# A change to a kernel

A Trainium2 kernel in raw Bass. Each change is traced through the code before it is run; then its result is given, and at the end why.

## The inputs

From the reference program:

~~~python
kernel_name = 'mk_conv_seq_d2_conv_nchw128_r4_8f1e76'
~~~

The reference program's inputs, by name, type and shape:

~~~text
x: float32 [8, 32, 32, 32]
L0_conv_ln1_g: float32 [32]
L0_conv_ln1_b: float32 [32]
L0_conv_scale: float32 [1]
L0_conv_q1: float32 [32, 32, 1, 1]
L0_conv_q3: float32 [32, 32, 3, 3]
L0_conv_k1: float32 [32, 32, 1, 1]
L0_conv_k3: float32 [32, 32, 3, 3]
L0_conv_v1: float32 [32, 32, 1, 1]
L0_conv_v3: float32 [32, 32, 3, 3]
L0_conv_o_w: float32 [32, 32, 1, 1]
L0_conv_ln2_g: float32 [32]
L0_conv_ln2_b: float32 [32]
L0_conv_g1: float32 [64, 32, 1, 1]
L0_conv_g3: float32 [64, 64, 3, 3]
L0_conv_i1: float32 [64, 32, 1, 1]
L0_conv_i3: float32 [64, 64, 3, 3]
L0_conv_r1: float32 [32, 64, 1, 1]
L1_conv_conv1_w: float32 [32, 32, 3, 3]
L1_conv_conv1_b: float32 [32]
L1_conv_conv2_w: float32 [32, 32, 3, 3]
L1_conv_conv2_b: float32 [32]
L1_conv_mask_w: float32 [32, 32, 3, 3]
L1_conv_mask_b: float32 [32]
L1_conv_q_w: float32 [32, 32, 1, 1]
L1_conv_q_b: float32 [32]
L1_conv_k_w: float32 [32, 32, 1, 1]
L1_conv_k_b: float32 [32]
L1_conv_v_w: float32 [32, 32, 1, 1]
L1_conv_v_b: float32 [32]
~~~

## The kernel

This version passes the check below. Parts that the changes do not touch are left out, as marked.

~~~python
from contextlib import ExitStack
import concourse.bass as bass
from concourse import mybir
F32 = mybir.dt.float32
BF16 = mybir.dt.bfloat16
ALU = mybir.AluOpType
ACT = mybir.ActivationFunctionType
AX = mybir.AxisListType
P = 128
B, C, H, W = 8, 32, 32, 32
PAIRS = B // 2
R = P // C
RH = H // R
BLK = RH * W
HH = H // 2
PW = W + 2
D = 4
EC = 64
EPS = 1e-5
SLOPE = 0.2
BANK = 512
HALF = HH * W
TH, TW = 4, 8
KH, KW = TH + 2, TW + 2
KEYS = KH * KW
TA, TB = HH // TH, W // TW
UNITS = TA * TB
UPB = UNITS // 2
KSLOT = 64
K_EQ, K_HEAD, K_SELJ, K_AVG, K_ID, K_WIN = 0, 32, 160, 164, 292, 420
K_END = K_WIN + UPB * KEYS
V_BC1, V_BC2, V_BM, V_BQ, V_BK, V_BV, V_SCALE, V_LN, V_OW = 0, 1, 2, 3, 4, 5, 6, 7, 7 + 4 * W
V_END = V_OW + D * C
WD = W // D
SLOTS = D + 3
HD = HH * WD
I_MEAN, I_SHIFT, I_MOMENT, I_WAIT, I_BLOCK_VAR, I_VAR, I_RSTD, I_CENTER, I_BIAS = range(9)
S_CONV, S_ACT = 0, BLK
class Signal:
    def __init__(self, sem, per_pair):
        self.sem, self.per_pair = sem, per_pair
    def at(self, pair, k):
        return pair * self.per_pair + k
    def done(self, pair):
        return self.at(pair, self.per_pair)
def wait_done(engine, signal, pair):
    if pair >= 0:
        engine.wait_ge(signal.sem, signal.done(pair))
def build(nc, x, shape_consts, vectors, w1_qkv, w3_qkv, w1_gi, w3_gi, conv_w, l1_qkv, r1_t, out):
    with ExitStack() as ctx:
        def sb(name, shape, dt=F32):
            return ctx.enter_context(nc.sbuf_tensor(name, shape, dt))
        def two(name, shape):
            return [sb(f"{name}_{n}", shape) for n in range(2)]
        def sem(name):
            return ctx.enter_context(nc.semaphore(name))
        def signal(name, per_pair=1):
            return Signal(sem(name), per_pair)
        ps = ctx.enter_context(nc.psum_tensor("ps", [P, 8, BANK], F32))
        kc = sb("kc", [P, K_END])
        vec = sb("vec", [P, V_END])
        w1a = sb("w1a", [C, 3 * C])
        w3a = sb("w3a", [C, 3, 3, 3 * C])
        w1b = sb("w1b", [EC, 2 * C])
        w3b = sb("w3b", [EC, 3, 2, 3 * EC])
        w_conv = sb("w_conv", [P, 3, 3, 3, C])
        w_ref = sb("w_ref", [P, 3, 3, 2, C])
        w_qk = sb("w_qk", [P, 3, 2, 2, C])
        w_v = sb("w_v", [P, 3, C])
        w_gi = sb("w_gi", [P, 3, 3, 2, EC])
        w_bd = sb("w_bd", [P, 3, P])
        w_r1 = sb("w_r1", [P, 2, C])
        ident_bf = sb("ident_bf", [P, P], BF16)
        win_bf = sb("win_bf", [P, UPB * KEYS], BF16)
        inv_scale = sb("inv_scale", [P, 1])
        half_bm = sb("half_bm", [P, 1])
# ... lines 77 to 98 left out
        act_s = two("act_s", [P, 2, RH + 2, PW])
# ... lines 100 to 102 left out
        msk = two("msk", [P, HALF])
# ... lines 104 to 111 left out
        wsm = two("wsm", [P, 3, UNITS])
        out1 = two("out1", [P, HALF])
        pv = sb("pv", [P, HALF])
        out_s = two("out_s", [P, HALF])
        s_consts, s_vec = sem("shape_consts_loaded"), sem("vectors_loaded")
        s_w, s_wb, s_diag = sem("qkv_weights_loaded"), sem("gate_weights_loaded"), sem("other_weights_loaded")
        s_zero_bd, s_zero = sem("weights_cleared"), sem("borders_cleared")
        s_half, s_pad = sem("neg_half_set"), sem("ln1_borders_cleared")
        s_fold, s_wready = sem("folds_in_psum"), sem("constants_prepared")
        s_wgi, s_wref = sem("gate_weights_prepared"), sem("refine_weights_prepared")
        s_x, s_out = [[sem(f"{t}_{p}") for p in range(PAIRS)] for t in ("x_loaded", "out_stored")]
        g_ln = [[signal(f"ln{n + 1}_steps_{p}", (8, 6)[n]) for p in range(PAIRS)] for n in range(2)]
        g_sq = [signal("ln1_squares"), signal("ln2_squares")]
        g_gain = [signal("ln1_gain"), signal("ln2_gain")]
        g_rs = [signal("ln1_rstd"), signal("ln2_rstd")]
        g_pl = {e: signal(f"ln1_planes_{e}", 2) for e in ("dve", "act")}
        s_ln1 = [sem(f"ln1_planes_{p}") for p in range(PAIRS)]
        g_qkt, g_qkt_sb = signal("qkt_in_psum", 2), signal("qkt_in_sbuf", 2)
        g_v4, g_v4_sb = signal("v4_in_psum"), signal("v4_in_sbuf")
        g_gram, g_rep = signal("gram_in_psum"), signal("scores_by_head")
        g_score, g_pexp = signal("score_steps", 11), signal("head_exp")
        g_y, g_x1 = signal("attn_out_in_psum"), signal("x1_done")
        g_edge2 = signal("ln2_edges")
        g_i, g_gelu, g_gi = signal("gate_info_in_psum", 4), signal("gelu_done", 4), signal("gated", 4)
        g_r1, g_x2, g_x2e = signal("r1_in_psum"), signal("x2_done"), signal("x2_edges")
        g_c1, g_in, g_avg = signal("conv1_in_psum"), signal("inorm_steps", 8), signal("inorm_averages", 2)
        g_inr, g_hn, g_lr = signal("inorm_rstd_and_bias", 2), signal("conv1_normalised"), signal("lrelu_done")
        g_up, g_down = signal("strip_rows_above"), signal("strip_rows_below")
        g_rf, g_th, g_o1 = signal("refine_in_psum"), signal("tanh_done"), signal("out1_in_sbuf", 2)
        g_xm, g_xme = signal("masked_steps", 2), signal("masked_edges")
        g_q, g_k, g_v = signal("q_in_psum"), signal("k_in_psum"), signal("v_in_psum", 2)
        g_q_sb, g_k_sb, g_v_sb = signal("q_in_sbuf"), signal("k_in_sbuf", 2), signal("v_in_sbuf", 2)
        g_xw = signal("key_windows")
        g_s, g_sm, g_we = signal("sims_in_psum", 2), signal("window_softmax_steps", 10), signal("window_exp", 2)
        g_t, g_t_sb = signal("probs_t_in_psum", 2), signal("probs_t_in_sbuf", 2)
        g_pv, g_pv_sb = signal("window_out_in_psum"), signal("window_out_in_sbuf")
        g_res, g_fin = signal("residual_steps", 3), signal("final_steps", 2)
        block = ctx.enter_context(nc.Block())
        LAST = PAIRS - 1
        def back_bank(pair):
            return 0 if pair == LAST - 1 else 4
        def flat(t):
            return t.rearrange("p y x -> p (y x)")
        def rows32(g):
            return slice(C * g, C * g + C)
        def interior(t):
            return t[:, 1:1 + HH, 1:1 + W]
        def image_rows(t):
            return t.rearrange("p (y x) -> p y x", x=W)
        def half_planes(pair, s, g):
            at = (1 + HH * (g % 2)) * WD
            return sh_ln1[pair % 2][rows32(s), :, g // 2, at:at + HD]
        def half_slots(pair, s, g):
            return ln1_out[pair % 2][rows32(g), s:s + D, :]
        def x_half(t, pair, g):
            i, h = g // 2, g % 2
            return t[pair, 2 * h * C:2 * h * C + 2 * C, BLK * i:BLK * i + BLK].rearrange("(r c) m -> c r m", r=2)
        def edge_copies(copy, t):
            for g in (0, 2):
                copy(t[rows32(g), HH + 1, :], t[rows32(g + 1), 1, :])
                ins = copy(t[rows32(g + 1), 0, :], t[rows32(g), HH, :])
            return ins
        W_QKV, W_OTHER, W_GI = 3, 7, 3
        Z_BD = 4
        BORDERS = 23
        @block.sync
        def _(sp):
            def load(pair, groups):
                for g in groups:
                    sp.dma_start(x_in[rows32(g), pair, :].rearrange("p (r m) -> p r m", r=2), x_half(x, pair, g))\
                      .then_inc(s_x[pair], 16)
            def ln1_planes(pair):
                wait_done(sp, g_ln[0][pair], 0)
                wait_done(sp, g_v4, pair - 2)
                for g in range(R):
                    for s in range(R):
                        sp.dma_start(half_planes(pair, s, g), half_slots(pair, s, g)).then_inc(s_ln1[pair], 16)
            def store(pair):
                wait_done(sp, g_fin, pair)
                for g in range(R):
                    sp.dma_start(x_half(out, pair, g), out_s[pair % 2][rows32(g), :].rearrange("p (r m) -> p r m", r=2))\
                      .then_inc(s_out[pair], 16)
            load(0, (0, 1))
            sp.dma_start(vec[:, :], vectors).then_inc(s_vec, 16)
            sp.dma_start(w1b[:, :], w1_gi).then_inc(s_wb, 16)
            sp.dma_start(w3b[:, :, :, :], w3_gi).then_inc(s_wb, 16)
# ... lines 198 to 200 left out
            for r in range(R):
                sp.dma_start(w_bd[rows32(r), :, rows32(r)], l1_qkv).then_inc(s_diag, 16)
            sp.wait_ge(s_pad, 4)
            wait_done(sp, g_ln[0][0], 0)
            for g in (2, 3):
                sp.dma_start(half_planes(0, 1, g), half_slots(0, 1, g)).then_inc(s_ln1[0], 16)
            for h in range(2):
                sp.dma_start(w_r1[EC * h:EC * h + EC, h, :], r1_t).then_inc(s_diag, 16)
            for r in range(R):
                for dx in range(3):
                    sp.dma_start(w_conv[rows32(r), dx, :, :, :], conv_w[C * dx:C * dx + C]).then_inc(s_diag, 16)
            load(3, range(R))
            ln1_planes(2)
# ... lines 214 to 219 left out
        def _(pool):
            def border(t):
                nc.gpsimd.memset(t[:, 0:HH + 2:HH + 1, :], 0.0).then_inc(s_zero, 1)
                nc.gpsimd.memset(t[:, 1:1 + HH, 0:PW:PW - 1], 0.0).then_inc(s_zero, 1)
            def rstd(n, pair):
                g = g_ln[n][pair]
                t = ln_s[n][pair % 2]
                pool.wait_ge(g.sem, g.at(0, 4))
                nc.gpsimd.tensor_tensor(t[:, 3, :], t[:, 2, :], neg_half[:, :], ALU.pow)\
                  .then_inc(g_rs[n].sem, 1)
            def inorm_rstd(pair):
                v = inorm_v[pair % 2]
                pool.wait_ge(g_in.sem, g_in.at(pair, 8))
                nc.gpsimd.tensor_tensor(v[:, I_RSTD, :], v[:, I_VAR, :], neg_half[:, 0:2], ALU.pow)\
                  .then_inc(g_inr.sem, 1)
                pool.wait_ge(g_inr.sem, g_inr.at(pair, 1))
                nc.gpsimd.tensor_tensor(v[:, I_BIAS, :], v[:, I_CENTER, :], v[:, I_RSTD, :], ALU.mult)\
                  .then_inc(g_inr.sem, 1)
            def residual(pair):
                n, g = pair % 2, g_res
                pool.wait_ge(g_xm.sem, g_xm.at(pair, 1))
                wait_done(pool, g_fin, pair - 2)
                nc.gpsimd.tensor_tensor(omm[n][:, :], ones[:, :], msk[n][:, :], ALU.subtract).then_inc(g.sem, 1)
                wait_done(pool, g_o1, pair)
                if pair >= 2:
                    pool.wait_ge(s_out[pair - 2], 64)
                nc.gpsimd.tensor_tensor(out_s[n][:, :], msk[n][:, :], out1[n][:, :], ALU.mult).then_inc(g.sem, 1)
                wait_done(pool, g_x2, pair)
                pool.wait_ge(g.sem, g.at(pair, 2))
                t = image_rows(out_s[n][:, :])
                nc.gpsimd.tensor_tensor(t, t, interior(x2[pair]), ALU.add).then_inc(g.sem, 1)
            def final(pair):
                n, g = pair % 2, g_fin
                wait_done(pool, g_res, pair)
                wait_done(pool, g_pv_sb, pair)
                nc.gpsimd.tensor_tensor(pv[:, :], pv[:, :], omm[n][:, :], ALU.mult).then_inc(g.sem, 1)
                pool.wait_ge(g.sem, g.at(pair, 1))
                nc.gpsimd.tensor_tensor(out_s[n][:, :], out_s[n][:, :], pv[:, :], ALU.add).then_inc(g.sem, 1)
            nc.gpsimd.memset(neg_half[:, :], -0.5).then_inc(s_half, 1)
            for t in sh_ln1:
                for at in (0, (H + 1) * WD):
                    nc.gpsimd.memset(t[:, :, :, at:at + WD].rearrange("p d i m -> p (d i) m"), 0.0).then_inc(s_pad, 1)
            pool.wait_ge(s_half, 1)
            rstd(0, 0)
            rstd(0, 1)
            for n in range(2):
                border(ln2_out[n])
            nc.gpsimd.memset(ones[:, :], 1.0).then_inc(s_zero, 1)
            for n in range(2):
                border(xm[n])
            for t in x2:
                border(t)
            for n in range(2):
                for i in range(2):
                    nc.gpsimd.memset(act_s[n][:, i, 0:RH + 2:RH + 1, :], 0.0).then_inc(s_zero, 1)
                nc.gpsimd.memset(hn[n][:, :, :, 0:PW:PW - 1].rearrange("p i y x -> p (i y) x"), 0.0).then_inc(s_zero, 1)
            for n in range(2):
                nc.gpsimd.memset(prob[n][:, :, KEYS:KSLOT], 0.0).then_inc(s_zero, 1)
            rstd(0, 2)
            rstd(0, 3)
            rstd(1, 0)
            pool.wait_ge(s_diag, 16 * (R + 2 + 3 * R))
            for dx in range(3):
                nc.gpsimd.tensor_copy(w_ref[:, dx, :, :, :].rearrange("p y k o -> p k y o"), w_conv[:, dx, 1:3, :, :])\
                  .then_inc(s_wref, 1)
            pool.wait_ge(s_zero, BORDERS + 2)
            rstd(1, 1)
            inorm_rstd(0)
            rstd(1, 2)
            residual(0)
            final(0)
            inorm_rstd(1)
            rstd(1, 3)
            residual(1)
# ... lines 294 to 300 left out
        def _(act):
# ... lines 302 to 307 left out
            def copy(o, i):
                return nc.scalar.activation(o, i, ACT.Copy)
            def load_exp_table():
                nc.scalar.activation(table_in[:, :], neg_half[:, 0:1], ACT.Exp)
            def squares(n, pair):
                g = g_ln[n][pair]
                act.wait_ge(g.sem, g.at(0, 2))
                nc.scalar.activation(ln_q[n][pair % 2][:, :, :], ln_c[n][pair % 2][:, :, :], ACT.Square).then_inc(g_sq[n].sem, 1)
            def gate_weights():
                act.wait_ge(s_fold, 2)
                for s in range(3):
                    gi_f = ps[:, 4 + s, 0:6 * EC].rearrange("p (m y o) -> p m y o", m=2, o=EC)
                    copy(w_gi[:, :, s, :, :].rearrange("p y m o -> p m y o"), gi_f).then_inc(s_wgi, 1)
            def ln1_planes(pair, i):
                wait_done(act, g_ln[0][pair], 0)
                todo = [(s, g) for g in (2 * i, 2 * i + 1) for s in (1, 2)]
                for s, g in todo if pair else [t for t in todo if t not in ((1, 0), (1, 2), (1, 3))]:
                    ins = copy(half_planes(pair, s, g), half_slots(pair, s, g))
                ins.then_inc(g_pl["act"].sem, 1)
            def qk_t_evac(pair, i):
                act.wait_ge(g_qkt.sem, g_qkt.at(pair, i + 1))
                wait_done(act, g_gram, pair - 2)
                copy(qk_t[pair % 2][:, i, :], ps[:, i, :]).then_inc(g_qkt_sb.sem, 1)
            def v4_evac(pair):
                wait_done(act, g_v4, pair)
                wait_done(act, g_y, pair - 2)
                copy(v4[pair % 2][:, :, :].rearrange("p i m -> p (i m)"), ps[:, 2, :]).then_inc(g_v4_sb.sem, 1)
            def head_exp(pair):
                act.wait_ge(g_score.sem, g_score.at(pair, 5))
                nc.scalar.activation(sm[:, 2, :], sm[:, 1, :], ACT.Exp).then_inc(g_pexp.sem, 1)
            def ln2_edges(pair):
                wait_done(act, g_ln[1][pair], 0)
                edge_copies(copy, ln2_out[pair % 2]).then_inc(g_edge2.sem, 1)
            def gelu(pair, g):
                act.wait_ge(g_i.sem, g_i.at(pair, g + 1))
                wait_done(act, g_gi, pair - 1)
                nc.scalar.activation(gate[EC:P, g, :], ps[0:EC, g, :], ACT.Gelu).then_inc(g_gelu.sem, 1)
            def gelus(pair):
                for g in range(R):
                    gelu(pair, g)
            def x2_edges(pair):
                wait_done(act, g_x2, pair)
                edge_copies(copy, x2[pair]).then_inc(g_x2e.sem, 1)
            def inorm_apply(pair):
                n, b = pair % 2, back_bank(pair)
                wait_done(act, g_inr, pair)
                wait_done(act, g_lr, pair - 2)
                for i in range(2):
                    ins = nc.scalar.activation(hn[n][:, i, :, 1:1 + W], image_rows(ps[:, b + i, 0:BLK]), ACT.Identity,
                                               bias=inorm_v[n][:, I_BIAS, i:i + 1],
                                               scale=inorm_v[n][:, I_RSTD, i:i + 1])
                ins.then_inc(g_hn.sem, 1)
            def rows_above(pair):
                t = act_s[pair % 2]
                wait_done(act, g_lr, pair)
                for r in range(1, R):
                    ins = copy(t[rows32(r), :, 0, :], t[rows32(r - 1), :, RH, :])
                ins.then_inc(g_up.sem, 1)
            def refined(pair, k, g):
                b, at = back_bank(pair) + 2 * (g % 2), EC * (g // 2) + C * k
                return ps[at:at + C, b:b + 2, S_CONV:S_CONV + BLK]
            def tanh_mask(pair):
                wait_done(act, g_rf, pair)
                wait_done(act, g_res, pair - 2)
                for g in range(R):
                    at = EC * (g // 2) + C
                    ins = nc.scalar.activation(msk[pair % 2][rows32(g), :].rearrange("p (r m) -> p r m", r=2), refined(pair, 1, g),
                                               ACT.Tanh, bias=half_bm[at:at + C, 0:1], scale=0.5)
                ins.then_inc(g_th.sem, 1)
            def out1_evac(pair):
                wait_done(act, g_fin, pair - 2)
                for h in range(2):
                    if h == 1:
                        wait_done(act, g_xm, pair)
                    for g in (h, 2 + h):
                        at = EC * (g // 2)
                        ins = nc.scalar.activation(out1[pair % 2][rows32(g), :].rearrange("p (r m) -> p r m", r=2),
                                                   refined(pair, 0, g), ACT.Identity, bias=vec[at:at + C, V_BC2:V_BC2 + 1])
                    ins.then_inc(g_o1.sem, 1)
            def masked_edges(pair):
                wait_done(act, g_xm, pair)
                edge_copies(copy, xm[pair % 2]).then_inc(g_xme.sem, 1)
            def q_evac(pair):
                wait_done(act, g_q, pair)
                wait_done(act, g_s, pair - 2)
                nc.scalar.activation(flat(q_s[pair % 2][:, :, :]), ps[:, back_bank(pair), :], ACT.Identity,
                                     bias=vec[:, V_BQ:V_BQ + 1]).then_inc(g_q_sb.sem, 1)
            def k_evac(pair):
                wait_done(act, g_k, pair)
                half = (HH + 2) // 2 * PW
                for n in range(2):
                    nc.scalar.activation(flat(k_h[pair % 2][:, :, :])[:, half * n:half * n + half],
                                         ps[:, back_bank(pair) + 1 + n, 0:half], ACT.Identity,
                                         bias=vec[:, V_BK:V_BK + 1]).then_inc(g_k_sb.sem, 1)
            def key_windows(pair):
                t = xm[pair % 2]
                wait_done(act, g_xme, pair)
                act.wait_ge(g_xme.sem, g_xme.done(pair))
                wait_done(act, g_v, pair - 2)
                for a in range(TA):
                    windows = bass.AP(tensor=t, offset=TH * a * PW, ap=[[(HH + 2) * PW, P], [TW, TB], [PW, KH], [1, KW]])
                    ins = copy(xw[pair % 2][:, TB * a:TB * a + TB, :].rearrange("p b (y x) -> p b y x", x=KW), windows)
                ins.then_inc(g_xw.sem, 1)
            def window_exp(pair):
                for h in range(2):
                    act.wait_ge(g_sm.sem, g_sm.at(pair, 2 * h + 2))
                    pr = prob[pair % 2][:, UPB * h:UPB * h + UPB, 0:KEYS]
                    nc.scalar.activation(pr, pr, ACT.Exp).then_inc(g_we.sem, 1)
            def probs_t(pair):
                b = back_bank(pair)
                wait_done(act, g_pv, pair - 2)
                for h in range(2):
                    act.wait_ge(g_t.sem, g_t.at(pair, h + 1))
                    copy(flat(p_t[pair % 2][:, 4 * h:4 * h + 4, :]), ps[:, b + (3, 0)[h], :]).then_inc(g_t_sb.sem, 1)
            def pv_evac(pair):
                wait_done(act, g_pv, pair)
                wait_done(act, g_fin, pair - 1)
                by_unit = pv[:, :].rearrange("p (m h x) -> p h m x", h=2, x=TW)
                for h in range(2):
                    ins = nc.scalar.activation(by_unit[:, h], ps[:, back_bank(pair) + 1 + h, 0:HALF // 2]
                                               .rearrange("p (m x) -> p m x", x=TW), ACT.Identity,
                                               bias=vec[:, V_BV:V_BV + 1])
                ins.then_inc(g_pv_sb.sem, 1)
            act.wait_ge(s_half, 1)
            load_exp_table()
# ... lines 433 to 521 left out
            probs_t(3)
        @block.vector
        def _(dve):
            for t in (w_bd, w_r1, ps[:, 0, 0:12 * C], ps[:, 2, 0:3 * C]):
                nc.vector.memset(t[:], 0.0).then_inc(s_zero_bd, 1)
            for t in ln1_out:
                rows = t[:, :, :].rearrange("p d (y x) -> p d y x", x=WD)
                nc.vector.memset(rows[:, 0, :, 0], 0.0).then_inc(s_zero_bd, 1)
                nc.vector.memset(rows[:, 1 + D:SLOTS, :, WD - 1], 0.0).then_inc(s_zero_bd, 1)
            def folded_qkv():
                dve.wait_ge(s_fold, 1)
                qk_f = ps[:, 0, 0:12 * C].rearrange("p (d m y o) -> p d m y o", d=2, m=2, o=C)
                for d in range(2):
                    nc.vector.tensor_copy(w_qk[:, :, d, :, :].rearrange("p y m o -> p m y o"), qk_f[:, d])\
                      .then_inc(s_wready, 1)
                nc.vector.tensor_copy(w_v[:, :, :], ps[:, 2, 0:3 * C].rearrange("p (y o) -> p y o", o=C))\
                  .then_inc(s_wready, 1)
            def other_constants():
                nc.vector.reciprocal(inv_scale[:, :], vec[:, V_SCALE:V_SCALE + 1]).then_inc(s_wready, 1)
                nc.vector.tensor_scalar(half_bm[:, :], vec[:, V_BM:V_BM + 1], 0.5, None, ALU.mult)\
                  .then_inc(s_wready, 1)
                dve.wait_ge(s_consts, 16)
                nc.vector.tensor_copy(ident_bf[:, :], kc[:, K_ID:K_ID + P]).then_inc(s_wready, 1)
                nc.vector.tensor_copy(win_bf[:, :], kc[:, K_WIN:K_END]).then_inc(s_wready, 1)
            def ln_per_row(t, k):
                return t[:, k, :].unsqueeze(2).broadcast_to([P, HH, W])
            def ln_per_col(k):
                return vec[:, V_LN + W * k:V_LN + W * k + W].unsqueeze(1).broadcast_to([P, HH, W])
            def ln_center(n, src, pair):
                g, t = g_ln[n][pair], ln_s[n][pair % 2]
                x3 = image_rows(src)
                nc.vector.reduce_sum(t[:, 0, :], x3, AX.X).then_inc(g.sem, 1)
                dve.wait_ge(g.sem, g.at(0, 1))
                nc.vector.scalar_tensor_tensor(out=ln_c[n][pair % 2][:, :, :], in0=ln_per_row(t, 0), scalar=1.0 / W,
                                               in1=x3, op0=ALU.mult, op1=ALU.subtract).then_inc(g.sem, 1)
            def ln_var(n, pair):
                g, t = g_ln[n][pair], ln_s[n][pair % 2]
                wait_done(dve, g_sq[n], pair)
                nc.vector.reduce_sum(t[:, 1, :], ln_q[n][pair % 2][:, :, :], AX.X).then_inc(g.sem, 1)
                dve.wait_ge(g.sem, g.at(0, 3))
                nc.vector.tensor_scalar(t[:, 2, :], t[:, 1, :], 1.0 / W, EPS, ALU.mult, ALU.add).then_inc(g.sem, 1)
            def ln_gain(n, pair):
                g = g_ln[n][pair]
                dve.wait_ge(g.sem, g.at(0, 2))
                nc.vector.tensor_tensor(ln_d[n][pair % 2][:, :, :], ln_c[n][pair % 2][:, :, :], ln_per_col(2 * n), ALU.mult)\
                  .then_inc(g_gain[n].sem, 1)
            def ln_rescale(n, pair):
                g, t = g_ln[n][pair], ln_d[n][pair % 2]
                wait_done(dve, g_rs[n], pair)
                wait_done(dve, g_gain[n], pair)
                nc.vector.tensor_tensor(t[:, :, :], t[:, :, :], ln_per_row(ln_s[n][pair % 2], 3), ALU.mult)\
                  .then_inc(g.sem, 1)
                dve.wait_ge(g.sem, g.at(0, 5))
            def ln1_center(pair):
                dve.wait_ge(s_x[pair], 64)
                ln_center(0, x_in[:, pair, :], pair)
            def ln1_read(pair):
                for g in g_pl.values():
                    wait_done(dve, g, pair)
                if pair == 0:
                    dve.wait_ge(s_ln1[0], 32)
# ... lines 583 to 595 left out
            def ln1_planes(pair, i):
                wait_done(dve, g_ln[0][pair], 0)
                todo = [(s, g) for g in (2 * i, 2 * i + 1) for s in (0, 3)] + [(1, 0)] * (pair == i == 0)
                for s, g in todo:
                    ins = nc.vector.tensor_copy(half_planes(pair, s, g), half_slots(pair, s, g))
                ins.then_inc(g_pl["dve"].sem, 1)
            sm3 = [sm[:, k, :].rearrange("p (i e) -> p i e", e=D) for k in range(3)]
            def per_image(col):
                return sm[:, 3, col:col + 2].unsqueeze(2).broadcast_to([P, 2, D])
            def head_scores(pair):
                g = g_score
                wait_done(dve, g_gram, pair)
                eq = kc[:, K_EQ:K_EQ + C].unsqueeze(1).broadcast_to([P, 2 * D, C])
                nc.vector.tensor_tensor(sc_m[:, :, :], ps[:, 3, 0:2 * P].rearrange("p (e c) -> p e c", c=C),
                                        eq, ALU.mult).then_inc(g.sem, 1)
                dve.wait_ge(g.sem, g.at(pair, 1))
                nc.vector.reduce_sum(sc_d[:, :], sc_m[:, :, :], AX.X).then_inc(g.sem, 1)
            def head_max(pair):
                g = g_score
                wait_done(dve, g_rep, pair)
                nc.vector.tensor_scalar(sm[:, 0, :], ps[:, 3, 2 * P:2 * P + 2 * D], inv_scale[:, 0:1], None,
                                        ALU.mult).then_inc(g.sem, 1)
                dve.wait_ge(g.sem, g.at(pair, 3))
                nc.vector.reduce_max(sm[:, 3, 0:2], sm3[0], AX.X).then_inc(g.sem, 1)
                dve.wait_ge(g.sem, g.at(pair, 4))
                nc.vector.tensor_tensor(sm3[1], sm3[0], per_image(0), ALU.subtract).then_inc(g.sem, 1)
# ... lines 622 to 645 left out
            def heads(pair):
                head_scores(pair)
                head_max(pair)
                head_mix(pair)
            def ln2_center(pair):
                t = x1[pair % 2]
                wait_done(dve, g_y, pair)
                wait_done(dve, g_x2, pair - 2)
                nc.vector.tensor_tensor(t[:, :], ps[:, 3, :], x_in[:, pair, :], ALU.add).then_inc(g_x1.sem, 1)
                wait_done(dve, g_x1, pair)
                ln_center(1, t[:, :], pair)
            def ln2_apply(pair):
                g = g_ln[1][pair]
                ln_rescale(1, pair)
                wait_done(dve, g_i, pair - 2)
                nc.vector.tensor_tensor(interior(ln2_out[pair % 2]), ln_per_col(3), ln_d[1][pair % 2][:, :, :], ALU.subtract)\
                  .then_inc(g.sem, 1)
            def gated(pair):
                wait_done(dve, g_r1, pair - 1)
                for g in range(R):
                    dve.wait_ge(g_gelu.sem, g_gelu.at(pair, g + 1))
                    nc.vector.tensor_tensor(gi[EC * (g % 2):EC * (g % 2) + EC, g // 2, :], ps[EC:P, g, :],
                                            gate[EC:P, g, :], ALU.mult).then_inc(g_gi.sem, 1)
            def x2_sum(pair):
                wait_done(dve, g_r1, pair)
                nc.vector.tensor_tensor(interior(x2[pair]), image_rows(ps[:, 1, :]), image_rows(x1[pair % 2][:, :]), ALU.add)\
                  .then_inc(g_x2.sem, 1)
            def inorm(pair):
                g, v, b = g_in, inorm_v[pair % 2], back_bank(pair)
                wait_done(dve, g_c1, pair)
                for i in range(2):
                    ins = nc.vector.bn_stats(st6[:, i, :], ps[:, b + i, 0:BLK])
                ins.then_inc(g.sem, 1)
                dve.wait_ge(g.sem, g.at(pair, 1))
                nc.vector.memset(v[:, I_WAIT, :], 0.0)
                for i in range(2):
                    ins = nc.vector.bn_aggr(st[:, i, :], st6[:, i, :])
                ins.then_inc(g.sem, 1)
                dve.wait_ge(g.sem, g.at(pair, 2))
                nc.vector.tensor_scalar(v[:, I_BLOCK_VAR, :], st[:, :, 1], EPS, None, ALU.add).then_inc(g.sem, 1)
            def averages(pair, k):
                return ps[:, back_bank(pair) + 2, 2 * k:2 * k + 2]
            def inorm_mean(pair):
# ... lines 689 to 694 left out
                for i in range(2):
                    shift = v[:, I_SHIFT, i:i + 1]
                    ins = nc.vector.scalar_tensor_tensor(out=v[:, I_MOMENT, i:i + 1], in0=shift, scalar=shift,
                                                         in1=v[:, I_BLOCK_VAR, i:i + 1], op0=ALU.mult, op1=ALU.add)
                ins.then_inc(g.sem, 1)
                dve.wait_ge(g.sem, g.at(pair, 5))
                nc.vector.tensor_scalar(v[:, I_CENTER, :], v[:, I_MEAN, :], vec[:, V_BC1:V_BC1 + 1], -1.0,
                                        ALU.subtract, ALU.mult).then_inc(g.sem, 1)
            def variance(pair):
                dve.wait_ge(g_avg.sem, g_avg.at(pair, 2))
                nc.vector.tensor_copy(inorm_v[pair % 2][:, I_VAR, :], averages(pair, 1)).then_inc(g_in.sem, 1)
            def lrelu(pair):
                n = pair % 2
                wait_done(dve, g_hn, pair)
                wait_done(dve, g_rf, pair - 2)
                normalised = hn[n][:, :, :, :].rearrange("p i y x -> p i (y x)")
                nc.vector.scalar_tensor_tensor(out=act_s[n][:, :, 1:1 + RH, :].rearrange("p i y x -> p i (y x)"),
                                               in0=normalised, scalar=SLOPE, in1=normalised,
                                               op0=ALU.mult, op1=ALU.max).then_inc(g_lr.sem, 1)
            def rows_below(pair):
                t = act_s[pair % 2]
                wait_done(dve, g_lr, pair)
                for r in range(R - 1):
                    ins = nc.vector.tensor_copy(t[rows32(r), :, RH + 1, :], t[rows32(r + 1), :, 1, :])
                ins.then_inc(g_down.sem, 1)
            def activation(pair):
                lrelu(pair)
                rows_below(pair)
            def masked(pair):
                n, b = pair % 2, back_bank(pair)
                wait_done(dve, g_th, pair)
                nc.vector.tensor_scalar(msk[n][:, :], msk[n][:, :], 0.5, 0.5, ALU.mult, ALU.add).then_inc(g_xm.sem, 1)
                dve.wait_ge(g_xm.sem, g_xm.at(pair, 1))
                wait_done(dve, g_v, pair - 2)
                wait_done(dve, g_xw, pair - 2)
                nc.vector.tensor_tensor(interior(xm[n]).rearrange("p (r y) x -> p r y x", r=2),
                                        ps[:, b + 2:b + 4, S_ACT:S_ACT + BLK].rearrange("p r (y x) -> p r y x", x=W),
                                        image_rows(msk[n][:, :]).rearrange("p (r y) x -> p r y x", r=2), ALU.mult)\
                  .then_inc(g_xm.sem, 1)
            def v_evac(pair):
                wait_done(dve, g_pv, pair - 2)
                for h in range(2):
                    dve.wait_ge(g_v.sem, g_v.at(pair, h + 1))
                    nc.vector.tensor_copy(flat(v_t[pair % 2][:, 4 * h:4 * h + 4, :]), ps[:, back_bank(pair) + (3, 0)[h], :])\
                      .then_inc(g_v_sb.sem, 1)
            def window_softmax(pair):
                n, g = pair % 2, g_sm
                wait_done(dve, g_t, pair - 2)
                for h in range(2):
                    units = slice(UPB * h, UPB * h + UPB)
                    sims = ps[:, back_bank(pair) + 1 + h, 0:UPB * KEYS].rearrange("p (u k) -> p u k", k=KEYS)
                    dve.wait_ge(g_s.sem, g_s.at(pair, h + 1))
                    nc.vector.reduce_max(wsm[n][:, 0, units], sims, AX.X).then_inc(g.sem, 1)
                    dve.wait_ge(g.sem, g.at(pair, 2 * h + 1))
                    nc.vector.tensor_tensor(prob[n][:, units, 0:KEYS], sims, wsm[n][:, 0, units].unsqueeze(2)
                                            .broadcast_to([P, UPB, KEYS]), ALU.subtract).then_inc(g.sem, 1)
            def window_probs(pair):
                n, g = pair % 2, g_sm
                for h in range(2):
                    units = slice(UPB * h, UPB * h + UPB)
                    dve.wait_ge(g_we.sem, g_we.at(pair, h + 1))
                    nc.vector.reduce_sum(wsm[n][:, 1, units], prob[n][:, units, 0:KEYS], AX.X).then_inc(g.sem, 1)
                    dve.wait_ge(g.sem, g.at(pair, 3 * h + 5))
                    nc.vector.reciprocal(wsm[n][:, 2, units], wsm[n][:, 1, units]).then_inc(g.sem, 1)
                    dve.wait_ge(g.sem, g.at(pair, 3 * h + 6))
                    nc.vector.tensor_tensor(prob[n][:, units, 0:KEYS], prob[n][:, units, 0:KEYS], wsm[n][:, 2, units]
                                            .unsqueeze(2).broadcast_to([P, UPB, KEYS]), ALU.mult)\
                      .then_inc(g.sem, 1)
            def final(pair):
# ... lines 764 to 768 left out
                for h in range(2):
                    ins = nc.vector.scalar_tensor_tensor(
                        out=o[:, h], in0=ps[:, back_bank(pair) + 1 + h, 0:HALF // 2].rearrange("p (m x) -> p m x", x=TW),
                        scalar=vec[:, V_BV:V_BV + 1], in1=m[:, h], op0=ALU.add, op1=ALU.mult)
                ins.then_inc(g.sem, 1)
                dve.wait_ge(g.sem, g.at(pair, 1))
                nc.vector.tensor_tensor(out_s[n][:, :], out_s[n][:, :], pv[:, :], ALU.add).then_inc(g.sem, 1)
# ... lines 776 to 870 left out
        def _(pe):
# ... lines 872 to 884 left out
            def fold_gate_info():
                pe.wait_ge(s_wb, 32)
                for m in range(2):
                    for s in range(3):
                        for r in range(R):
                            mm = nc.tensor.matmul(ps[rows32(r), 4 + s, 3 * EC * m:3 * EC * m + 3 * EC],
                                                  w1b[:, C * m:C * m + C], w3b[:, s, m, :], start=True, stop=True)
                mm.then_inc(s_fold, 1)
            def qk(pair, i):
                for h in range(2):
                    for d in range(0, D, 2):
                        to = ps[:, i, 2 * P * h:2 * P * h + 2 * P]\
                            .rearrange("p (m d c) -> p d m c", m=2, d=D)[:, d:d + 2, :, :]
                        for dy in range(3):
                            y = HH * h + dy
                            mm = nc.tensor.matmul(to, sh_ln1[pair % 2][:, d, i, WD * y:WD * y + P],
                                                  w_qk[:, dy, :, :, :].rearrange("p d m c -> p (d m c)"),
                                                  start=(dy == 0), stop=(dy == 2), skip_group_check=True)
                mm.then_inc(g_qkt.sem, 1)
            def qk_banks_read(pair, i):
                if pair:
                    pe.wait_ge(g_qkt_sb.sem, g_qkt_sb.at(pair - 1, i + 1))
            def v_by_head(pair):
                for dy in range(3):
                    for d in range(D):
                        mm = nc.tensor.matmul(ps[rows32(d), 2, :], w_v[:, dy, :],
                                              sh_ln1[pair % 2][:, d, :, WD * dy:WD * dy + WD * H],
                                              start=(dy == 0), stop=(dy == 2))
                mm.then_inc(g_v4.sem, 1)
            def gram(pair):
                wait_done(pe, g_x1, pair - 1)
                wait_done(pe, g_qkt_sb, pair)
                for i in range(2):
                    t = qk_t[pair % 2][:, i, :].rearrange("p (h m k) -> p h m k", h=2, m=2)
                    for h in range(2):
                        mm = nc.tensor.matmul(ps[:, 3, P * i:P * i + P], t[:, h, 1, :], t[:, h, 0, :],
                                              start=(h == 0), stop=(h == 1))
                mm.then_inc(g_gram.sem, 1)
            def by_head(pair):
                pe.wait_ge(g_score.sem, g_score.at(pair, 2))
                nc.tensor.matmul(ps[:, 3, 2 * P:2 * P + 2 * D], kc[:, K_HEAD:K_HEAD + P], sc_d[:, :],
                                 start=True, stop=True).then_inc(g_rep.sem, 1)
            def attn_out(pair):
                wait_done(pe, g_score, pair)
                wait_done(pe, g_v4_sb, pair)
                for r in range(2):
                    for g in range(R):
                        i, h = g // 2, g % 2
                        mm = nc.tensor.matmul(ps[rows32(g), 3, BLK * r:BLK * r + BLK], mix[:, i, 2 * h + r, :],
                                              v4[pair % 2][:, i, :], start=True, stop=True)
                mm.then_inc(g_y.sem, 1)
            def front_read(pair, qkt_of, v_of):
                wait_done(pe, g_qkt_sb, qkt_of)
                wait_done(pe, g_v4_sb, v_of)
                wait_done(pe, g_x1, pair + 1 if pair < LAST else LAST)
                wait_done(pe, g_x2, pair - 1)
            def gate_info(pair, dy):
                if dy == 1:
                    wait_done(pe, g_ln[1][pair], 0)
                else:
                    wait_done(pe, g_edge2, pair)
                for dx in range(3):
                    for g in range(R):
                        mm = nc.tensor.matmul(ps[:, g, :], w_gi[rows32(g), dy, dx, :, :].rearrange("p m o -> p (m o)"),
                                              ln2_out[pair % 2][rows32(g), dy:dy + HH, dx:dx + W],
                                              start=(dy == 1 and dx == 0), stop=(dy == 2 and dx == 2))
                        if dy == 2 and dx == 2:
                            mm.then_inc(g_i.sem, 1)
            def reduce_1(pair):
                wait_done(pe, g_gi, pair)
                for g in range(R):
                    mm = nc.tensor.matmul(ps[rows32(g), 1, :], w_r1[:, g % 2, :], gi[:, g // 2, :], start=True, stop=True)
                mm.then_inc(g_r1.sem, 1)
            def back_banks_read(pair):
                wait_done(pe, g_t_sb, pair)
                wait_done(pe, g_pv_sb, pair)
# ... lines 961 to 972 left out
                mm.then_inc(g_c1.sem, 1)
            def average_mean(pair):
                pe.wait_ge(g_in.sem, g_in.at(pair, 2))
                nc.tensor.matmul(ps[:, back_bank(pair) + 2, 0:2], kc[:, K_AVG:K_AVG + P], st[:, :, 0],
                                 start=True, stop=True).then_inc(g_avg.sem, 1)
            def average_var(pair):
                pe.wait_ge(g_in.sem, g_in.at(pair, 6))
                nc.tensor.matmul(ps[:, back_bank(pair) + 2, 2:4], kc[:, K_AVG:K_AVG + P],
                                 inorm_v[pair % 2][:, I_MOMENT, :], start=True, stop=True).then_inc(g_avg.sem, 1)
            def refine(pair):
                b, t = back_bank(pair), act_s[pair % 2]
                wait_done(pe, g_lr, pair)
                for i in range(2):
                    for r in range(R):
                        g = 2 * i + r // 2
                        nc.tensor.matmul(ps[rows32(g), b + 2 + r % 2, S_ACT:S_ACT + BLK],
                                         kc[rows32(r), K_ID + C * r:K_ID + C * r + C], t[rows32(r), i, 1:1 + RH, 1:1 + W],
                                         start=True, stop=True)
                for dy in (1, 0, 2):
                    if dy == 0:
                        wait_done(pe, g_up, pair)
                    if dy == 2:
                        wait_done(pe, g_down, pair)
                    for dx in range(3):
                        for i in range(2):
                            for r in range(R):
                                mm = nc.tensor.matmul(ps[EC * i:EC * i + EC, b + r, S_CONV:S_CONV + BLK],
                                                      w_ref[rows32(r), dx, dy, :, :].rearrange("p k o -> p (k o)"),
                                                      t[rows32(r), i, dy:dy + RH, dx:dx + W],
                                                      start=(dy == 1 and dx == 0), stop=(dy == 2 and dx == 2))
                mm.then_inc(g_rf.sem, 1)
            def window_q(pair):
                t = xm[pair % 2]
                wait_done(pe, g_xm, pair)
                pe.wait_ge(g_o1.sem, g_o1.at(pair, 1))
                for a in range(TA):
                    rhs = t[:, 1 + TH * a:1 + TH * a + TH, 1:1 + W].rearrange("p y (b x) -> p b y x", x=TW)
                    mm = nc.tensor.matmul(ps[:, back_bank(pair), P * a:P * a + P], w_bd[:, 0, :], rhs,
                                          start=True, stop=True)
                mm.then_inc(g_q.sem, 1)
            def window_k(pair):
                wait_done(pe, g_xme, pair)
                wait_done(pe, g_o1, pair)
                half = (HH + 2) // 2 * PW
                for n in range(2):
                    mm = nc.tensor.matmul(ps[:, back_bank(pair) + 1 + n, 0:half], w_bd[:, 1, :],
                                          flat(xm[pair % 2][:, :, :])[:, half * n:half * n + half], start=True, stop=True)
                mm.then_inc(g_k.sem, 1)
            def window_scores(pair):
                wait_done(pe, g_q_sb, pair)
                wait_done(pe, g_k_sb, pair)
                for h in range(2):
# ... lines 1025 to 1036 left out
            def window_v(pair):
                wait_done(pe, g_xw, pair)
                for u in range(UNITS):
                    half, t = u % 2, u // 2
                    mm = nc.tensor.matmul(ps[KSLOT * half:KSLOT * half + KEYS, back_bank(pair) + (3, 0)[t // 4],
                                             P * (t % 4):P * (t % 4) + P],
                                          xw[pair % 2][:, u, :], w_bd[:, 2, :], start=True, stop=True)
                    if u % UPB == UPB - 1:
                        mm.then_inc(g_v.sem, 1)
            def probs_transposed(pair):
                for t in range(UNITS // 2):
                    if t % 4 == 0:
                        pe.wait_ge(g_v_sb.sem, g_v_sb.at(pair, t // 4 + 1))
                        pe.wait_ge(g_sm.sem, g_sm.at(pair, 3 * (t // 4) + 7))
                    mm = nc.tensor.transpose(ps[:, back_bank(pair) + (3, 0)[t // 4], P * (t % 4):P * (t % 4) + P],
                                             flat(prob[pair % 2][:, 2 * t:2 * t + 2, :]), kc[:, K_ID:K_ID + P])
                    if t % 4 == 3:
                        mm.then_inc(g_t.sem, 1)
# ... lines 1055 to 1094 left out
            qk(2, 1)
            pe.wait_ge(s_wgi, W_GI)
            front_read(0, 2, 1)
            for dy in (1, 0, 2):
                gate_info(0, dy)
            pe.wait_ge(s_diag, 16 * (R + 2 + 3 * R))
            pe.wait_ge(g_gi.sem, g_gi.at(0, 3))
            v_by_head(2)
            reduce_1(0)
            conv1(0)
            gram(2)
            average_mean(0)
            by_head(2)
            average_var(0)
            pe.wait_ge(s_ln1[3], 256)
            qk_banks_read(3, 0)
            qk(3, 0)
            attn_out(2)
            pe.wait_ge(s_wref, 3)
            refine(0)
            qk_banks_read(3, 1)
            wait_done(pe, g_x2, 0)
            qk(3, 1)
            front_read(1, 3, 2)
            for dy in (1, 0, 2):
                gate_info(1, dy)
            window_q(0)
            window_k(0)
# ... lines 1123 to 1173 left out
def shape_constants():
# ... lines 1175 to 1185 left out
    c[:, K_WIN:K_END] = np.tile(np.where(near, 0.0, -1e30), (1, UPB))
    return c
def kernel(**inputs):
# ... lines 1189 to 1194 left out
    def by_partition(v):
        return np.tile(v.reshape(C, 1), (R, 1))
    def spread_row(v):
        return np.tile(v.reshape(1, -1), (P, 1))
    def taps(w):
        return w.transpose(3, 1, 2, 0)
    o_rows = L0["o_w"].reshape(C, C // D, D).transpose(1, 2, 0)
    o_rows = np.tile(np.repeat(o_rows.reshape(C // D, D * C), D, axis=0), (R, 1))
# ... lines 1203 to 1221 left out
    for name, v in arrays.items():
        v = np.ascontiguousarray(v)
        feed[f"in_{name}"] = v
        args.append(nc.dram_tensor(f"in_{name}", v.shape, mybir.dt.from_np(v.dtype), kind="ExternalInput").ap())
    args.append(nc.dram_tensor("out_x", (PAIRS, P, 2 * BLK), F32, kind="ExternalOutput").ap())
# ... lines 1227 to 1230 left out
~~~

## The check

Each version is built for the chip and then run in the instruction-level simulator with its race detector on. The run must end, and the outputs must be finite and agree with the reference within bounds. A version can fail by a data race, a semaphore race, a deadlock, NaN or inf, wrong values, a read of memory that it has not written, or a refusal by the build. The simulator fills memory that was never written with NaN and refuses most reads of bytes that still belong to an earlier tile.

## Change 1, to the kernel above

~~~diff
--- before.py
+++ after.py
@@ -35,7 +35,7 @@
 SLOTS = D + 3
 HD = HH * WD
 I_MEAN, I_SHIFT, I_MOMENT, I_WAIT, I_BLOCK_VAR, I_VAR, I_RSTD, I_CENTER, I_BIAS = range(9)
-S_CONV, S_ACT = 0, BLK
+S_MASK, S_CONV, S_ACT = 0, BLK, BLK
 class Signal:
     def __init__(self, sem, per_pair):
         self.sem, self.per_pair = sem, per_pair
@@ -64,7 +64,6 @@
         w1b = sb("w1b", [EC, 2 * C])
         w3b = sb("w3b", [EC, 3, 2, 3 * EC])
         w_conv = sb("w_conv", [P, 3, 3, 3, C])
-        w_ref = sb("w_ref", [P, 3, 3, 2, C])
         w_qk = sb("w_qk", [P, 3, 2, 2, C])
         w_v = sb("w_v", [P, 3, C])
         w_gi = sb("w_gi", [P, 3, 3, 2, EC])
@@ -118,7 +117,7 @@
         s_zero_bd, s_zero = sem("weights_cleared"), sem("borders_cleared")
         s_half, s_pad = sem("neg_half_set"), sem("ln1_borders_cleared")
         s_fold, s_wready = sem("folds_in_psum"), sem("constants_prepared")
-        s_wgi, s_wref = sem("gate_weights_prepared"), sem("refine_weights_prepared")
+        s_wgi = sem("gate_weights_prepared")
         s_x, s_out = [[sem(f"{t}_{p}") for p in range(PAIRS)] for t in ("x_loaded", "out_stored")]
         g_ln = [[signal(f"ln{n + 1}_steps_{p}", (8, 6)[n]) for p in range(PAIRS)] for n in range(2)]
         g_sq = [signal("ln1_squares"), signal("ln2_squares")]
@@ -137,7 +136,7 @@
         g_c1, g_in, g_avg = signal("conv1_in_psum"), signal("inorm_steps", 8), signal("inorm_averages", 2)
         g_inr, g_hn, g_lr = signal("inorm_rstd_and_bias", 2), signal("conv1_normalised"), signal("lrelu_done")
         g_up, g_down = signal("strip_rows_above"), signal("strip_rows_below")
-        g_rf, g_th, g_o1 = signal("refine_in_psum"), signal("tanh_done"), signal("out1_in_sbuf", 2)
+        g_rf, g_th, g_o1 = signal("refine_in_psum"), signal("tanh_done"), signal("out1_in_sbuf")
         g_xm, g_xme = signal("masked_steps", 2), signal("masked_edges")
         g_q, g_k, g_v = signal("q_in_psum"), signal("k_in_psum"), signal("v_in_psum", 2)
         g_q_sb, g_k_sb, g_v_sb = signal("q_in_sbuf"), signal("k_in_sbuf", 2), signal("v_in_sbuf", 2)
@@ -278,10 +277,6 @@
             rstd(0, 2)
             rstd(0, 3)
             rstd(1, 0)
-            pool.wait_ge(s_diag, 16 * (R + 2 + 3 * R))
-            for dx in range(3):
-                nc.gpsimd.tensor_copy(w_ref[:, dx, :, :, :].rearrange("p y k o -> p k y o"), w_conv[:, dx, 1:3, :, :])\
-                  .then_inc(s_wref, 1)
             pool.wait_ge(s_zero, BORDERS + 2)
             rstd(1, 1)
             inorm_rstd(0)
@@ -363,27 +358,18 @@
                 for r in range(1, R):
                     ins = copy(t[rows32(r), :, 0, :], t[rows32(r - 1), :, RH, :])
                 ins.then_inc(g_up.sem, 1)
-            def refined(pair, k, g):
-                b, at = back_bank(pair) + 2 * (g % 2), EC * (g // 2) + C * k
-                return ps[at:at + C, b:b + 2, S_CONV:S_CONV + BLK]
+            def refined(pair, at):
+                b = back_bank(pair)
+                return ps[:, b:b + 2, at:at + BLK]
             def tanh_mask(pair):
                 wait_done(act, g_rf, pair)
                 wait_done(act, g_res, pair - 2)
-                for g in range(R):
-                    at = EC * (g // 2) + C
-                    ins = nc.scalar.activation(msk[pair % 2][rows32(g), :].rearrange("p (r m) -> p r m", r=2), refined(pair, 1, g),
-                                               ACT.Tanh, bias=half_bm[at:at + C, 0:1], scale=0.5)
-                ins.then_inc(g_th.sem, 1)
+                nc.scalar.activation(msk[pair % 2][:, :].rearrange("p (r m) -> p r m", r=2), refined(pair, S_MASK),
+                                     ACT.Tanh, bias=half_bm[:, 0:1], scale=0.5).then_inc(g_th.sem, 1)
             def out1_evac(pair):
                 wait_done(act, g_fin, pair - 2)
-                for h in range(2):
-                    if h == 1:
-                        wait_done(act, g_xm, pair)
-                    for g in (h, 2 + h):
-                        at = EC * (g // 2)
-                        ins = nc.scalar.activation(out1[pair % 2][rows32(g), :].rearrange("p (r m) -> p r m", r=2),
-                                                   refined(pair, 0, g), ACT.Identity, bias=vec[at:at + C, V_BC2:V_BC2 + 1])
-                    ins.then_inc(g_o1.sem, 1)
+                nc.scalar.activation(out1[pair % 2][:, :].rearrange("p (r m) -> p r m", r=2), refined(pair, S_CONV),
+                                     ACT.Identity, bias=vec[:, V_BC2:V_BC2 + 1]).then_inc(g_o1.sem, 1)
             def masked_edges(pair):
                 wait_done(act, g_xm, pair)
                 edge_copies(copy, xm[pair % 2]).then_inc(g_xme.sem, 1)
@@ -528,6 +514,7 @@
                 rows = t[:, :, :].rearrange("p d (y x) -> p d y x", x=WD)
                 nc.vector.memset(rows[:, 0, :, 0], 0.0).then_inc(s_zero_bd, 1)
                 nc.vector.memset(rows[:, 1 + D:SLOTS, :, WD - 1], 0.0).then_inc(s_zero_bd, 1)
+            nc.vector.memset(ps[:, 7, 0:BLK], 0.0)
             def folded_qkv():
                 dve.wait_ge(s_fold, 1)
                 qk_f = ps[:, 0, 0:12 * C].rearrange("p (d m y o) -> p d m y o", d=2, m=2, o=C)
@@ -979,6 +966,21 @@
                 pe.wait_ge(g_in.sem, g_in.at(pair, 6))
                 nc.tensor.matmul(ps[:, back_bank(pair) + 2, 2:4], kc[:, K_AVG:K_AVG + P],
                                  inorm_v[pair % 2][:, I_MOMENT, :], start=True, stop=True).then_inc(g_avg.sem, 1)
+            def refine_conv(pair, k, at):
+                b, t = back_bank(pair), act_s[pair % 2]
+                for dy in (1, 0, 2):
+                    if dy == 0:
+                        wait_done(pe, g_up, pair)
+                    if dy == 2:
+                        wait_done(pe, g_down, pair)
+                    for dx in range(3):
+                        for i in range(2):
+                            for r in range(R):
+                                mm = nc.tensor.matmul(ps[rows32(2 * i + r // 2), b + r % 2, at:at + BLK],
+                                                      w_conv[rows32(r), dx, k, dy, :],
+                                                      t[rows32(r), i, dy:dy + RH, dx:dx + W],
+                                                      start=(dy == 1 and dx == 0), stop=(dy == 2 and dx == 2))
+                return mm
             def refine(pair):
                 b, t = back_bank(pair), act_s[pair % 2]
                 wait_done(pe, g_lr, pair)
@@ -988,23 +990,12 @@
                         nc.tensor.matmul(ps[rows32(g), b + 2 + r % 2, S_ACT:S_ACT + BLK],
                                          kc[rows32(r), K_ID + C * r:K_ID + C * r + C], t[rows32(r), i, 1:1 + RH, 1:1 + W],
                                          start=True, stop=True)
-                for dy in (1, 0, 2):
-                    if dy == 0:
-                        wait_done(pe, g_up, pair)
-                    if dy == 2:
-                        wait_done(pe, g_down, pair)
-                    for dx in range(3):
-                        for i in range(2):
-                            for r in range(R):
-                                mm = nc.tensor.matmul(ps[EC * i:EC * i + EC, b + r, S_CONV:S_CONV + BLK],
-                                                      w_ref[rows32(r), dx, dy, :, :].rearrange("p k o -> p (k o)"),
-                                                      t[rows32(r), i, dy:dy + RH, dx:dx + W],
-                                                      start=(dy == 1 and dx == 0), stop=(dy == 2 and dx == 2))
-                mm.then_inc(g_rf.sem, 1)
+                refine_conv(pair, 2, S_MASK)
+                refine_conv(pair, 1, S_CONV).then_inc(g_rf.sem, 1)
             def window_q(pair):
                 t = xm[pair % 2]
                 wait_done(pe, g_xm, pair)
-                pe.wait_ge(g_o1.sem, g_o1.at(pair, 1))
+                wait_done(pe, g_o1, pair)
                 for a in range(TA):
                     rhs = t[:, 1 + TH * a:1 + TH * a + TH, 1:1 + W].rearrange("p y (b x) -> p b y x", x=TW)
                     mm = nc.tensor.matmul(ps[:, back_bank(pair), P * a:P * a + P], w_bd[:, 0, :], rhs,
@@ -1012,7 +1003,6 @@
                 mm.then_inc(g_q.sem, 1)
             def window_k(pair):
                 wait_done(pe, g_xme, pair)
-                wait_done(pe, g_o1, pair)
                 half = (HH + 2) // 2 * PW
                 for n in range(2):
                     mm = nc.tensor.matmul(ps[:, back_bank(pair) + 1 + n, 0:half], w_bd[:, 1, :],
@@ -1110,7 +1100,6 @@
             qk_banks_read(3, 0)
             qk(3, 0)
             attn_out(2)
-            pe.wait_ge(s_wref, 3)
             refine(0)
             qk_banks_read(3, 1)
             wait_done(pe, g_x2, 0)
~~~

### Trace

1. The hunks in order.
 - Constants: `S_MASK, S_CONV, S_ACT = 0, BLK, BLK`, with BLK = 8·32 = 256.
 - Buffers and semaphores: `w_ref` and `s_wref` go, and `g_o1` becomes one increment per pair.
 - Pool: the `s_diag` wait and three copies into `w_ref` go.
 - ScalarE: `refined` becomes all 128 partitions of banks b and b+1. `tanh_mask` and `out1_evac` become one instruction each, and the `g_xm` wait goes.
 - VectorE: a new memset of bank 7, columns 0:256, with no increment.
 - TensorE: new `refine_conv`, called twice by `refine`. `window_q` waits for the whole of `g_o1`, and `window_k` drops that wait. The `s_wref` wait before `refine(0)` goes.

2. Weights. The old copy gave w_ref[p, dx, y, k, o] = w_conv[p, dx, 1+k, y, o]; k=0 fed `out1` and k=1 fed the mask. The new calls are `refine_conv(pair, 2, S_MASK)` and `refine_conv(pair, 1, S_CONV)`, so tap set 2 makes the mask and set 1 the output, as before. The operand `w_conv[rows32(r), dx, k, dy, :]` has 32 partitions and 32 contiguous columns. `t[rows32(r), ...]` starts on the same partitions, so the row tiles agree.

3. Is w_conv loaded before `refine(0)` without the `s_wref` wait? TensorE runs `pe.wait_ge(s_diag, 16 * (R + 2 + 3 * R))` = 16·18 = 288 before `v_by_head(2)`. The issues on that semaphore are 4 + 2 + 12 = 18 DMAs, so 288 means all have landed. `refine(0)` is later on the same queue. That wait covers it.

4. Destinations of `refine_conv`: `ps[rows32(2 * i + r // 2), b + r % 2, at:at + BLK]`. With i=0, r=0..3 gives (q0,b), (q0,b+1), (q1,b), (q1,b+1); with i=1 it gives q2 and q3 likewise. Eight (i, r) pairs fill eight distinct bank × quadrant places, each fed by a single row tile. In bank b, r=0 takes q0 and q2 while r=2 takes q1 and q3. The Trainium skill's PSUM page quotes AWS that different row tiles cannot access one bank at the same time, while its measured collision between row tiles is on one bank × quadrant. No two row tiles here share a quadrant of a bank, so the measured fault does not arise; the AWS wording leaves a little doubt.

5. Accumulation. The first matmul of each place is dy=1, dx=0 with start, and the last is dy=2, dx=2 with stop; nine matmuls per place. The mask group ends everywhere before the second call starts. Does the start at columns 256:512 harm the mask in columns 0:256 of the same bank? It clears bits and not data, as the PSUM page of the Trainium skill states, and no later matmul adds to the mask columns. The mask sums stand.

6. The identity copies go to banks b+2 and b+3 at 256:512, untouched by the convolution. Overwriting conv1 in banks b and b+1: `refine` waits on `g_lr`, incremented by `lrelu` after `wait_done(dve, g_hn, pair)`, and `inorm_apply` is the last printed reader of conv1. The bn_stats reads precede `lrelu` on VectorE. Ordered.

7. Evacuation layout. The partition group is g = 2i + r//2, and bank r%2 supplies the half of the strip. `msk[...].rearrange("p (r m) -> p r m", r=2)` is [128, 2, 256], and `ps[:, b:b + 2, at:at + BLK]` has the same shape. `masked` multiplies it with banks b+2:b+4 at S_ACT, which the identity matmuls lay out with the same g and r%2. `half_bm[:, 0:1]` and `vec[:, V_BC2:V_BC2 + 1]` are now read on every partition. `by_partition` tiles a channel vector R times, which gives each quadrant its channels; the lines that assemble the columns are left out.

8. The dropped `g_xm` wait in `out1_evac`. Formerly the h=1 part read banks b+2 and b+3, which VectorE reads in `masked`. Now ScalarE reads only b and b+1 at columns 256:512, and VectorE only b+2 and b+3, so the two engines use different banks. `tanh_mask` precedes `masked` through `g_th`. The WAR waits, `g_res` for msk and `g_fin` for out1, remain.

9. Counts on `g_o1`: one increment per pair, and `wait_done` uses per_pair 1. `residual` and `window_q` wait for pair+1. `window_q` overwrites bank b, and its wait covers both reads because tanh comes earlier: `g_rf` leads to tanh, `g_th`, `g_xm`. `window_k` writes b+1 and b+2. Where printed it follows `window_q(0)` on TensorE, so it inherits `g_o1`; `g_xme` follows `g_xm`, which covers b+2. The calls for later pairs are left out. A new cycle? `out1_evac` now depends on less than before, and its `g_fin` wait already stood before the first increment. None appears.

10. The memset. Who needs it? KEYS = 60, so `window_v` writes partitions 0:60 and 64:124, while `v_evac` reads all 128 partitions of bank b+3. Partitions 60:64 and 124:128 of bank 7 were formerly filled at 0:256 by the convolution and at 256:512 by the identity. Now only the identity remains, and the memset supplies columns 0:256. For pair 2, b = 0 and bank 3 was written whole by `attn_out` (two blocks of 256, all quadrants). The second half uses bank b, filled whole by `window_q` (4·128 columns). So every such byte is written and finite. A later start changes bits, not these data.

11. Is the memset ordered without an increment? It stands at the head of VectorE's queue, a strict FIFO. The first printed TensorE write to bank 7 is `refine(0)`, which waits on `g_lr`, incremented by a much later VectorE instruction that itself follows many semaphore round trips. The folds use banks 0, 2 and 4 to 6. `v_evac` reads after `g_v`, downstream of that chain. The target is fp32, legal for VectorE. Left-out early TensorE lines cannot be checked for bank 7.

12. Pool's removed wait on `s_diag`: what else relied on it? The following `rstd` and `inorm_rstd` wait on their own semaphores and read none of those weights. `s_zero` counts do not include the removed copies or the new memset.

13. Unwritten columns elsewhere: bank b+2 at 0:256 no longer gets convolution data. `k_evac` reads 0:306, which `window_k` writes; `masked` reads 256:512, which the identity writes. `window_scores` is left out, but sims are its output.

14. Weighing: no fault found in printed lines. The riskiest new access is the full-partition read of bank 7 in `v_evac`, closed by `nc.vector.memset(ps[:, 7, 0:BLK], 0.0)` and ordered by `wait_done(pe, g_lr, pair)`. The remaining doubt lies in left-out program order and in a bank conflict there. The forecast is that the version will pass.

Verdict before the run: it passes the check (chance of passing: 87 in 100).

### Result

The version passed the check. It also gave the right result on a Trainium2 chip.

## Why change 1 passed

A near version read memory that it had not written, or went out of bounds:

~~~text
RuntimeError: Attempt to read data for psum tensor ps (id: 1) accessed memory that's partially uninitialized
~~~

From that version to this one:

~~~diff
--- before.py
+++ after.py
@@ -515,4 +515,5 @@
                 nc.vector.memset(rows[:, 0, :, 0], 0.0).then_inc(s_zero_bd, 1)
                 nc.vector.memset(rows[:, 1 + D:SLOTS, :, WD - 1], 0.0).then_inc(s_zero_bd, 1)
+            nc.vector.memset(ps[:, 7, 0:BLK], 0.0)
             def folded_qkv():
                 dve.wait_ge(s_fold, 1)
~~~

The change could most easily have broken in PSUM bytes that the old convolution filled as a by-product. KEYS = 60 and KSLOT = 64, so `window_v` writes partitions 0:60 and 64:124, while `v_evac` copies `ps[:, back_bank(pair) + (3, 0)[h], :]`, all 128 partitions and 512 columns. For pair 0 the first half reads bank 7.

In the passing kernel, `ps[EC * i:EC * i + EC, b + r, S_CONV:S_CONV + BLK]` with r = 3 and S_CONV = 0 filled bank 7, columns 0:256, on every partition. The new `b + r % 2` reaches only banks 4 and 5. The identity matmuls still fill columns 256:512 of bank 7, so partitions 60:64 and 124:128 in columns 0:256 lose their writer.

`nc.vector.memset(ps[:, 7, 0:BLK], 0.0)` writes them. It is the only line that the near version lacks, and that version's message is a read of `ps` that is "partially uninitialized". The message does not name the reader; `v_evac` of pair 0 is likely.

The deciding rule, from the message and the stated check, is that every byte that a copy reads from PSUM must have been written. The memset has no increment, but `refine(0)` waits for `g_lr`, which a later VectorE instruction increments. The second half reads bank 4, which `window_q` fills with 4·128 columns. In pair 2 `v_evac` reads bank 3, filled by `attn_out`, then bank 0, filled by `window_q`.

The trace in hindsight. Step 10 decided it: it found the gap at partitions 60:64 and 124:128 from KEYS = 60, saw that the old convolution had filled columns 0:256 of bank 7, and closed the gap with the memset. The near version's message confirms that this line is needed.

The pass settles, for the simulator, the doubt in step 11 about left-out TensorE writes to bank 7, and that of step 9 about the order of later pairs. Step 4's doubt about row tiles is answered on a chip only as far as the reported right result goes. Steps 7, 9, 11 and 13 rested partly on left-out lines, and said so: the column assembly, the calls for later pairs, the early TensorE lines and `window_scores`.

To carry over. When a change moves matmul outputs to fewer PSUM banks, list the later reads of the banks it leaves that span more partitions or columns than their own producer writes, and find which line now writes the remainder.
